# A change to a kernel

A Trainium2 kernel in raw Bass. Each change is traced through the code before it is run; then its result is given, and at the end why.

## The inputs

From the reference program:

~~~python
kernel_name = 'mk_flamingo_gated_d2_seqx_r8_786ae6'
~~~

The reference program's inputs, by name, type and shape:

~~~text
x: float32 [16, 56, 128]
ctx_1024: float32 [16, 1500, 128]
mask_BxS2_ff1: float32 [16, 1500]
mask_BxS2_if1: int32 [16, 1500]
g_xattn: float32 [2]
g_ffn: float32 [2]
L0_xattn_wq: float32 [128, 128]
L0_xattn_wk: float32 [128, 128]
L0_xattn_wv: float32 [128, 128]
L0_xattn_ln_gamma: float32 [128]
L0_xattn_ln_beta: float32 [128]
L0_xattn_dense_w: float32 [128, 128]
L0_xattn_dense_b: float32 [128]
L0_ffn_w_gate: float32 [512, 128]
L0_ffn_w_up: float32 [512, 128]
L0_ffn_w_down: float32 [128, 512]
L1_xattn_W_q: float32 [128, 128]
L1_xattn_b_q: float32 [128]
L1_xattn_W_k: float32 [128, 128]
L1_xattn_b_k: float32 [128]
L1_xattn_W_v: float32 [128, 128]
L1_xattn_b_v: float32 [128]
L1_xattn_W_o: float32 [128, 128]
L1_xattn_b_o: float32 [128]
L1_ffn_gate_w: float32 [8, 128]
L1_ffn_w1: float32 [512, 8, 128]
L1_ffn_b1: float32 [8, 512]
L1_ffn_w2: float32 [128, 8, 512]
L1_ffn_b2: float32 [8, 128]
~~~

## The kernel

This version passes the check below. Parts that the changes do not touch are left out, as marked.

~~~python
from contextlib import ExitStack
import concourse.bass as bass
from concourse import mybir
ALU = mybir.AluOpType
ACT = mybir.ActivationFunctionType
AX = mybir.AxisListType
F32 = mybir.dt.float32
BF16 = mybir.dt.bfloat16
I32 = mybir.dt.int32
B, S, D = 16, 56, 128
S2 = 1500
H, DK = 16, 8
T, TK = 12, 125
GT, NG = 4, 3
NT = B // 2
# ... lines 16 to 18 left out
INNER = 512
FC = INNER // 128
# ... lines 21 to 25 left out
KCW = S2 // KC
# ... lines 27 to 42 left out
KSW = NPAIR * S2 + 128 - TK
# ... lines 44 to 136 left out
def build(nc, xh, ctxT, m0, m1, gates, rows, bq, bk, wkv0, affine0, dense0, wg0, wu0, wd0, wq1, wk1, wv1, wo1,
          gatew, w1, b1, w2, b2, bv, ident_in, hmask_in, hmask1_in, pmask_in,
          rank_in, out):
    with ExitStack() as ctx:
# ... lines 141 to 143 left out
        def sem(name):
            if name not in sems:
                sems[name] = ctx.enter_context(nc.semaphore(name))
            return sems[name]
# ... lines 148 to 157 left out
        ident = sb("ident", [128, 128])
        identb = sb("identb", [128, 128], BF16)
        onesf = sb("onesf", [128, 128])
        hmask = sb("hmask", [128, H])
# ... lines 162 to 170 left out
        row = sb("row", [128, 4, D])
# ... lines 172 to 176 left out
        affine = sb("affine", [128, 2])
        eps_q = sb("eps_q", [128, NT])
        wq0_sb = sb("wq0_sb", [128, D])
        dense_sb = sb("dense_sb", [128, D])
# ... lines 181 to 186 left out
        em = sb("em", [128, B * T])
        emcat = sb("emcat", [128, B * T, 3])
        mi = sb("mi", [128, B * T], I32)
        keep = sb("keep", [128, B * T])
        kscale = sb("kscale", [128, B * T])
        kbias = sb("kbias", [128, B * T])
        kept = sb("kept", [128, B])
        anykept = sb("anykept", [128, B])
        cT = [sb(f"cT{n}", [128, S2]) for n in range(2)]
# ... lines 196 to 199 left out
        ss = sb("ss", [128, 2, 2 * GT])
        sdk = sb("sdk", [128, 2, 2 * GT])
        rk = sb("rk", [128, 2, GT, 4])
        arena = sb("arena", [128, 8264])
        KN = arena[:, 0:3072].rearrange("p (s t d) -> p s t d", s=6, t=GT)
        VN = arena[:, 3072:6216].rearrange("p (s t d) -> p s t d", s=6, t=GT)
        SQ = arena[:, 6216:8264].rearrange("p (s n) -> p s n", s=2)
        hT = arena[:, 0:2 * FC * B * S].rearrange("p (s c n) -> p s c n", s=2, c=FC)
        wgu = sb("wgu", [128, 2, INNER])
        wdn = sb("wdn", [128, FC, D])
# ... lines 210 to 232 left out
        KP = [[sb(f"KP{n}_{k}", [128, S2], BF16) for k in range(3)] for n in range(2)]
        krest = kvall[:, :, :].rearrange("p b n -> p (b n)")[:, 0:S2]
        QP = [sb(f"QP{k}", [128, 2, 128], BF16) for k in range(3)]
        QD = [[sb(f"QD{n}_{k}", [128, 2, S], BF16) for k in range(3)] for n in range(2)]
# ... lines 237 to 241 left out
        Vp = [sb(f"Vp{n}", [128, T, NPAIR, PW]) for n in range(2)]
# ... lines 243 to 254 left out
        w1_sb = [wgu[:, n, :] for n in range(2)]
# ... lines 256 to 261 left out
        pd = sb("pd", [128, NT])
        pgT = sb("pgT", [ND * E, 128])
        pgd = sb("pgd", [128, ND, E])
        xd = t0[:, 0:ND, :]
        ps = ctx.enter_context(nc.psum_tensor("ps", [128, 8, 512], F32))
        ps2 = ps[:, :, :].rearrange("p b n -> p (b n)")
        def bank4(k):
            return ps2[:, 512 * k:512 * k + 1024].rearrange("p (t d) -> p t d", t=NT)
        def nd_place(t):
            return (2, KVW * t) if t < 2 else ((t - 2) // 3, KVW * ((t - 2) % 3))
        mixed = nc.dram_tensor("mixed", (B, H * S, DK), F32, kind="Internal").ap()
        x_flat = nc.dram_tensor("x_flat", (B * S, D), F32, kind="Internal").ap()
        pg_flat = nc.dram_tensor("pg_flat", (B * S, E), F32, kind="Internal").ap()
        block = ctx.enter_context(nc.Block())
        def bc(ap, n, shape):
            return ap.unsqueeze(n).broadcast_to(shape)
        def x_of(n):
            return x[:].rearrange("p t d -> p (t d)")[:, bass.ds(n * D, D)]
        @block.sync
# ... lines 281 to 294 stand in the diff
                sp.dma_start(cT[par][:], ctxT[:, bass.ds(b * S2, S2)]).then_inc(sem(f"ctx0_in{par}"), 16)
            def pair0(i):
                first = isinstance(i, int) and i == 0
                for par in range(2):
                    if not (first and par == 0):
                        load_ctx0(2 * i + par, par, not first)
# ... lines 301 to 307 stand in the diff
                             (gw_sb[:], gatew), (b2_sb[:], b2)):
                sp.dma_start(dst, src).then_inc(sem("late_in"), 16)
            for par in range(2):
                sp.wait_ge(sem("y_ready"), NG * (B - 1 + par))
                sp.dma_start(cT[par][:], ctxT[:, S2 * par:S2 * par + S2]).then_inc(sem(f"ctx1_in{par}"), 16)
            def mix_out(tiles, done):
                for i in tiles:
                    for par in range(2):
                        sp.dma_start(mixed[2 * i + par].rearrange("(h s) e -> s h e", h=H),
                                     att[HALF * par:HALF * par + S, i, :].rearrange("s (h e) -> s h e", h=H)
                                     ).then_inc(sem(done), 16)
            def mix_in(tiles, done):
                for par in range(2):
                    sp.dma_start(att[HALF * par:HALF * par + S, tiles, :],
                                 mixed.rearrange("(i two) (s j) e -> two s i (j e)", two=2, s=S)[par][:, tiles, :]
                                 ).then_inc(sem(done), 16)
            sp.wait_ge(sem("att0_ready"), 1)
            mix_out(range(0, 2), "mix_out0")
            sp.wait_ge(sem("mix_out0"), 64)
# ... lines 327 to 331 left out
            def load_ctx1(at):
                w, par = 2 * at[0] + at[1], at[1]
                sp.wait_ge(sem("side_ready"), filled(prev(at), "V2"))
                sp.dma_start(cT[par][:], ctxT[:, bass.ds((w + 2) * S2, S2)]).then_inc(sem(f"ctx1_in{par}"), 16)
            def spread(rows, j):
                return rows[1 + j:128:STRIDE, :]
            def stack(b, par, first_pair):
                if first_pair:
                    sp.wait_ge(sem(f"ks{par}_ready"), 3 - par)
                else:
                    sp.wait_ge(sem("sc_ready"), T * (b - 1))
                sp.wait_ge(sem("kp3_ready"), b + 1)
                for j, part in enumerate(KEY_PART):
                    sp.dma_start(spread(KS[par], j)[:, 0:NPAIR * S2].rearrange("r (p n) -> r p n", p=NPAIR),
# ... lines 346 to 364 left out
                        sp.wait_ge(sem("h_ready"), 8 * (e - 1))
                    sp.dma_start(w1_sb[par], w1[:, bass.ds(e * INNER, INNER)]).then_inc(sem(f"w1_in{par}"), 16)
                    sp.dma_start(b1_sb[par][:], b1[:, bass.ds(e * FC, FC)]).then_inc(sem(f"b1_in{par}"), 16)
                    if not first:
                        sp.wait_ge(sem("down_ready"), 2 * (e - 1))
                    sp.dma_start(w2_sb[par], w2[:, bass.ds(e * INNER, INNER)]).then_inc(sem(f"w2_in{par}"), 16)
            experts(0)
            for ready, count, src, flat, dst, name in (("e_var", NT, x, x_flat, xd, "xd"),
                                                       ("pg_ready", 1, pg, pg_flat, pgd[:], "pgd")):
                sp.wait_ge(sem(ready), count)
                for par in range(2):
                    sp.dma_start(flat.rearrange("(i two s) d -> two s i d", two=2, s=S)[par],
                                 src[HALF * par:HALF * par + S, :, :]).then_inc(sem(name + "_out"), 16)
                sp.wait_ge(sem(name + "_out"), 32)
                sp.dma_start(dst, flat.rearrange("(t p) d -> p t d", p=128)).then_inc(sem(name + "_in"), 16)
            with sp.Fori(1, E // 2) as i:
                experts(i)
            sp.wait_ge(sem("moe_done"), 2 * E)
# ... lines 383 to 389 stand in the diff
                pe.wait_ge(sem("x_in"), 32)
                if half:
                    pe.wait_ge(sem("q0_in"), half)
                for t in range(4):
                    ins = nc.tensor.transpose(ps[:, bank, D * t:D * t + D], x[:, 4 * half + t, :], ident[:])
                ins.then_inc(sem("xT0_ps"), 1)
            def query_rows(half, bank):
                pe.wait_ge(sem("xT0_ready"), half + 1)
                for t in range(4 * half, 4 * half + 4):
                    ins = nc.tensor.matmul(ps[:, bank, D * (t % 4):D * (t % 4) + D], xT[:, D * t:D * t + D],
                                           wq0_sb[:], start=True, stop=True)
                ins.then_inc(sem("q0_ps"), 1)
            def turned_query(i, bank):
                pe.wait_ge(sem("qrow_ready"), i + 1)
                if bank == 6:
                    pe.wait_ge(sem("kv_read"), 2 * i + 1)
                nc.tensor.transpose(ps[:, bank, 0:D], xe[:], ident[:]).then_inc(sem("qT_ps"), 1)
            def y_group(b, par, g, first):
                n = NG * b + g
                if first:
                    pe.wait_ge(sem("wkv_ready" if g == 0 else "ctx0_in0"), 2 if g == 0 else 16)
                    if g == 0:
                        pe.wait_ge(sem("ctx0_first"), 16)
                else:
                    if g == 0:
                        pe.wait_ge(sem(f"ctx0_in{par}"), loads(b, par))
                    pe.wait_ge(sem("vn_ready"), n - 2)
                for t in range(GT):
                    c0 = (GT * g + t) * TK
                    ins = nc.tensor.matmul(ps2[0:TK, 1024 * g + 256 * t:1024 * g + 256 * t + 256],
                                           cT[par][:, c0:c0 + TK], wkv[:, 0:2, :].rearrange("p k d -> p (k d)"),
                                           start=True, stop=True)
                ins.then_inc(sem("y_ready"), 1)
            def kv_group(b, par, g, first, last):
                n = NG * b + g
                if g == 0 and first:
                    pe.wait_ge(sem("q0_in" if par else "wq0_ready"), 2 if par else 1)
                elif g == 0:
                    pe.wait_ge(sem("kv_read"), b - 1)
                    if par == 0:
                        pe.wait_ge(sem("qT_relu"), b // 2)
                pe.wait_ge(sem("kp_ready"), n + 1)
                if last:
                    pe.wait_ge(sem("vn_ready"), n + 1)
                s6 = NG * par + g
                for t in range(GT):
# ... lines 436 to 448 stand in the diff
                    bank, c = nd_place(t)
                    nc.tensor.matmul(ps[r:r + HALF, bank, c:c + KVW],
                                     qT[:, HALF * b:HALF * b + HALF], kvall[:, b, :], start=True, stop=True)
                    ins = nc.tensor.matmul(ps[r:r + HALF, bank, c:c + D],
                                           qk[:, HALF * b:HALF * b + HALF], hbeta[:], start=False, stop=True,
                                           skip_group_check=True)
                return ins
            def pair(i):
                first = isinstance(i, int) and i == 0
                last = isinstance(i, int) and i == B // 2 - 1
                for g in range(NG):
                    y_group(2 * i + 1, 1, g, False)
                    kv_group(2 * i, 0, g, first, last)
                    if first and g == 0:
                        query_rows(0, 7)
                    if first and g == 1:
                        turned_rows(1, 7)
                    if first and g == 2:
                        query_rows(1, 7)
                for g in range(NG):
                    if not last:
                        y_group(2 * i + 2, 0, g, False)
# ... lines 471 to 479 left out
            def chain(at, unit, n, bank):
# ... lines 481 to 488 left out
                if unit == "AT":
                    pe.wait_ge(sem("mix_in0" if n < 2 else "mix_in1"), 32)
                    return nc.tensor.transpose(ps[:, bank, 0:D], att[:, n, :], ident[:])
                if unit == "DE":
                    has_freed("AT")
                    return nc.tensor.matmul(ps[:, bank, 0:D], rowsT[:, z, :], dense_sb[:], start=True, stop=True)
                if unit == "XT":
                    pe.wait_ge(sem("xq_ready"), n + 1)
                    return nc.tensor.transpose(psb[:, 0:D], xqb[:, z, :], identb[:])
# ... lines 498 to 504 left out
                if unit == "HT":
                    pe.wait_ge(sem("hq_ready"), n + 1)
                    for c in range(FC):
                        ins = nc.tensor.transpose(psb[:, 128 * c:128 * c + 128], hqb[:, z, 128 * c:128 * c + 128],
                                                  identb[:])
# ... lines 510 to 518 left out
                if unit == "LT":
                    pe.wait_ge(sem("xn_ready"), n + 1)
                    return nc.tensor.transpose(ps[:, bank, 0:D], nrm[:, z, :], ident[:])
                has_freed("LT")
                return nc.tensor.matmul(ps[:, bank, 0:D], wq1_sb[:], rowsT[:, z, :], start=True, stop=True)
            def fill(at, unit, b, par):
# ... lines 525 to 528 left out
                if unit[0] == "K":
                    k = int(unit[1])
                    if k == 0:
                        if isinstance(b, int) and b == 0:
                            pe.wait_ge(sem("late_in"), LATE)
                        pe.wait_ge(sem(f"ctx1_in{par}"), loads(b, par))
                    ins = nc.tensor.matmul(ps[:, bank, 0:KCW], wk1_sb[:], cT[par][:, KCW * k:KCW * k + KCW],
                                           start=True, stop=True)
                elif unit[0] == "V":
                    g = int(unit[1])
                    for t in range(GT):
                        c0 = (GT * g + t) * TK
                        ins = nc.tensor.matmul(ps[0:TK, bank, 128 * t:128 * t + 128], cT[par][:, c0:c0 + TK],
# ... lines 542 to 552 left out
                elif unit == "SH":
                    pe.wait_ge(sem("mneg_ready"), b + 1)
                    for c in range(CH):
                        for k in range(2):
                            lo, hi = max(128 * c, HQ2 * k), min(128 * c + 128, HQ2 * k + HQ2)
                            if lo < hi:
                                r = ONES + 32 * k
                                ins = nc.tensor.matmul(ps[r:r + 1, bank, lo - HQ2 * k:hi - HQ2 * k],
                                                       mneg[:, c:c + 1], identb[:, lo - 128 * c:hi - 128 * c],
                                                       start=True, stop=True)
                elif unit == "OT":
                    pe.wait_ge(sem("o_ready"), b + 1)
                    wanted = ident[:].rearrange("p (q n) -> p q n", q=4)
                    for c in range(2):
                        for k in range(2):
                            lhs, at0 = O[:, PAIRW * c + S * k:PAIRW * c + S * k + S], OTW * (2 * c + k) + DK * (1 - k)
                            lo = (DK + 1) * k
                            ins = nc.tensor.matmul(ps[HALF * par:HALF * par + S, bank, at0:at0 + 4 * (DK + 1)],
                                                   lhs, wanted[:, :, lo:lo + DK + 1], start=True, stop=True)
                elif unit == "FT":
                    pe.wait_ge(sem("an_ready"), 2 * b + 2)
                    ins = nc.tensor.transpose(ps[:, bank, 0:D], an[:], ident[:])
                elif unit == "FO":
                    ins = nc.tensor.matmul(ps[:, bank, 0:D], anT[:], wo1_sb[:], start=True, stop=True)
                else:
                    pe.wait_ge(sem("xe_ready"), b + 1)
                    ins = nc.tensor.transpose(ps[:, bank, 0:D], xe[:], ident[:])
# ... lines 580 to 586 left out
            nc.tensor.matmul(ps[:, 3, 0:3], onesf[:], wabs[:], start=True, stop=True).then_inc(sem("wsum_ps"), 1)
            pe.wait_ge(sem("kept_ready"), 1)
            nc.tensor.matmul(ps[:, 7, 0:B], onesf[0:TK, :], kept[0:TK, :], start=True, stop=True)
# ... lines 590 to 606 left out
            def scores(at, t, k, first):
                b, par = 2 * at[0] + at[1], at[1]
                n = b * T + t
# ... lines 610 to 614 left out
                for p in range(4 * k, 4 * k + 4):
                    c0 = S2 * p + TK * t
# ... lines 617 to 621 left out
            def weigh(b, par, t, first):
                n = b * T + t
# ... lines 624 to 626 left out
                for p in range(NPAIR):
                    r, c = PW * (p % 4), PAIRW * (p // 4)
                    ins = nc.tensor.matmul(ps[r:r + PW, 7, c:c + PAIRW], Vp[par][0:TK, t, p, :],
                                           P[t % 2][0:TK, PAIRW * p:PAIRW * p + PAIRW],
                                           start=(t == 0 and p < 4), stop=(t == T - 1), skip_group_check=True)
                ins.then_inc(sem("pv_done"), 1)
            def window(at, first_pair):
# ... lines 634 to 642 left out
                for t in range(T):
# ... lines 644 to 649 left out
                    elif not first:
                        weigh(w - 1, 1 - par, T - 1, first_pair)
# ... lines 652 to 662 left out
            weigh(B - 1, 1, T - 1, False)
# ... lines 664 to 694 left out
            def second_biases():
                pe.wait_ge(sem("pgd_in"), 16)
                pe.wait_ge(sem("pg_ready"), 1)
                nc.tensor.transpose(ps[0:ND * E, 7, 0:128], pgd[:].rearrange("p t e -> p (t e)"),
                                    ident[:]).then_inc(sem("pgT_ps"), 1)
# ... lines 700 to 719 left out
        def _(act):
            def fill_ones(n, lo, hi):
                nc.scalar.copy(KSF[n][:, lo:hi], two_ones[:].broadcast_to([128, hi - lo])).then_inc(sem(f"ks{n}_ready"), 1)
# ... lines 723 to 734 left out
            def turned_rows(half, bank):
                act.wait_ge(sem("xT0_ps"), half + 1)
                nc.scalar.copy(xT[:, 512 * half:512 * half + 512], ps[:, bank, :]).then_inc(sem("xT0_ready"), 1)
# ... lines 738 to 747 left out
            def turned_query(i, bank):
                nc.scalar.activation(qT[:, bass.ds(D * i, D)], ps[:, bank, 0:D], ACT.Relu, scale=affine[:, 0:1],
                                     bias=affine[:, 1:2]).then_inc(sem("qT_relu"), 1)
# ... lines 751 to 764 left out
            def values(n, k):
                act.wait_ge(sem("kn_ready"), n + 1)
                act.wait_ge(sem("emc_ready"), n + 1)
                for t in range(GT):
# ... lines 769 to 779 left out
                nc.scalar.activation(qk[:, cols], qT[:, cols], ACT.Copy,
                                     scale=ks2[:, par:par + 1]).then_inc(sem("qk_ready"), 1)
            def pair(i):
                first = isinstance(i, int) and i == 0
                for par in range(2):
                    for g in range(NG):
                        k = NG * par + g
                        n = NG * (2 * i + par) + g
                        square(2 * i + par, par, g, first)
                        if first and k == 4:
                            query_rows(0, 7)
                        if first and k == 5:
                            turned_rows(1, 7)
                        if g == 0 and not first:
                            key_sums(2 * i + par - 2, par)
                        if k >= 4 and not first:
                            beta_queries(2 * i + k - 6, k - 4, i - 1)
                        if k == 2 and not first:
# ... lines 798 to 805 stand in the diff
                            act.wait_ge(sem("q_var"), i + 1)
                            if not first:
                                act.wait_ge(sem("qT_relu"), i)
# ... lines 809 to 821 stand in the diff
                                raised_query(i - 1)
                        if k == 5:
                            scaled_query(i)
            in_pairs(act, pair, B // 2)
            key_sums(B - 2, 0)
            values(NG * B - 1, SLOTS - 1)
            act.wait_ge(sem("qT_ps"), NT)
            turned_query(NT - 1, 3)
            act.wait_ge(sem("qT_relu"), NT)
            raised_query(NT - 1)
# ... lines 832 to 838 stand in the diff
                g = int(unit[1])
                act.wait_ge(sem("side_ready"), filled(at, unit))
                if g == 0 and not (fixed(b) and b < 2):
                    act.wait_ge(sem("pv_done"), T * (b - 1))
                nc.scalar.copy(Vp[par][0:TK, GT * g:GT * g + GT, :, 1:1 + 2 * DK],
                               ps[0:TK, bank_of(at, unit), :].rearrange("p (t j d) -> p t j d", t=GT, j=NPAIR)
                               ).then_inc(sem("side_free"), 1)
            def key_part1(at, unit, b, par):
                k = int(unit[1])
                act.wait_ge(sem("side_ready"), filled(at, unit))
                if k == 0 and not (fixed(b) and b == 0):
                    act.wait_ge(sem("kp3_ready"), b)
                cols = slice(KCW * k, KCW * k + KCW)
                nc.scalar.activation(krest[:, cols], ps[:, bank_of(at, unit), 0:KCW],
                                     ACT.Identity, bias=bk_sb[:]).then_inc(sem("side_free"), 1)
                act.wait_ge(sem("side_free"), emptied(at, unit))
                nc.scalar.copy(KP[par][0][:, cols], krest[:, cols]).then_inc(sem("kp1_ready"), 1)
            def key_part2(b, par):
# ... lines 857 to 901 left out
            def exponentials(b, par, t, first):
                n = b * T + t
# ... lines 904 to 907 left out
                src = ps[0:TK, 2 * (t % 2):2 * (t % 2) + 2, 0:HQ2]
                nc.scalar.activation(P[t % 2][0:TK, :].rearrange("p (k n) -> p k n", k=2), src, ACT.Exp,
                                     scale=kscale[0:TK, bass.ds(n, 1)],
                                     bias=kbias[0:TK, bass.ds(n, 1)]).then_inc(sem("p_ready"), 1)
            def take_sums(at, b):
                act.wait_ge(sem("pv_done"), T * (b + 1))
# ... lines 914 to 923 left out
            def pair1(i):
                for par in range(2):
                    w, at = 2 * i + par, (i, par)
                    has = units(at)
                    for t in range(T):
# ... lines 929 to 960 left out
                    if u == 0 and not first_pair:
                        act.wait_ge(sem("down_ready"), 2 * (e - 1))
                    nc.scalar.activation(hT[:, par, c, 8 * S * k:8 * S * k + 8 * S], ps[:, u % 4, 0:8 * S],
                                         ACT.Gelu_apprx_tanh,
                                         bias=b1_sb[par][:, c:c + 1]).then_inc(sem("h_ready"), 1)
            def pair2(i):
                for par in range(2):
                    inner(2 * i + par, par, isinstance(i, int) and i == 0)
            in_pairs(act, pair2, E // 2)
        @block.gpsimd
        def _(pool):
            for n in range(2):
                nc.gpsimd.memset(Vp[n][:], 0.0)
            for n in range(2):
                ins = nc.gpsimd.memset(QS[n], 0.0)
            ins.then_inc(sem("zeroed"), 1)
            pool.wait_ge(sem("zeroed"), 1)
            for n in range(2):
# ... lines 979 to 985 stand in the diff
                pool.wait_ge(sem("rk_ready"), n + 1)
                nc.gpsimd.tensor_tensor(VN[0:TK, k, :, D:D + 3], emcat[0:TK, bass.ds(b * T + GT * g, GT), :],
                                        rk[0:TK, k % 2, :, 1:4], ALU.mult).then_inc(sem("emc_ready"), 1)
                pool.wait_ge(sem("kn_ready"), n + 1)
                kn = KN[0:TK, k, :, :]
                nc.gpsimd.tensor_tensor(kn, kn, bc(row[0:TK, GAMMA, :], 1, [TK, GT, D]),
                                        ALU.mult).then_inc(sem("kg_ready"), 1)
                pool.wait_ge(sem("kg_ready"), n + 1)
                nc.gpsimd.tensor_tensor(kn, kn, bc(row[0:TK, BETA, :], 1, [TK, GT, D]),
                                        ALU.add).then_inc(sem("kb0_ready"), 1)
            def pair(i):
                for par in range(2):
                    for g in range(NG):
                        keys(2 * i + par, par, g, isinstance(i, int) and i == 0)
            in_pairs(pool, pair, B // 2)
            def key_part3(b, par):
                pool.wait_ge(sem("kp2_ready"), b + 1)
                nc.gpsimd.tensor_tensor(KP[par][2][:], krest, KP[par][1][:], ALU.subtract).then_inc(sem("kp3_ready"), 1)
            def parts(n):
                z = slot(n)
                pool.wait_ge(sem("qrest_ready"), n + 1)
                nc.gpsimd.tensor_tensor(QP[1][:, z, :], qrest[:, z, :], onesf[:], ALU.mult).then_inc(sem("qp1_ready"), 1)
# ... lines 1008 to 1010 left out
            def masked(par, n):
                z = slot(n)
                nc.gpsimd.tensor_tensor(Qb[par][:], bc(QP[0][:, z, HALF * par:HALF * par + S], 1, [128, H, S]),
                                        bc(hmask1[:], 2, [128, H, S]), ALU.mult).then_inc(sem("qb_ready"), 1)
            def queries(b, par, n, at):
# ... lines 1016 to 1022 left out
                for k in range(3):
                    ins = nc.gpsimd.tensor_tensor(QD[par][k][:], bc(QP[k][:, z, HALF * par:HALF * par + S], 1,
                                                                    [128, 2, S]),
                                                  bc(pmask[:], 2, [128, 2, S]), ALU.mult)
# ... lines 1027 to 1068 left out
                queries(2 * i + 3, 1, i + 1, (i, 0))
                if not first:
                    last_deviation(i - 1)
                if chained:
                    deviation(i + 2, 2)
            for i in range(LOOPED[0]):
                pair1(i)
            with pool.Fori(*LOOPED) as i:
                pair1(i)
            for i in range(LOOPED[1], B // 2 - 1):
                pair1(i)
            key_part3(B - 1, 1)
            last_deviation(NT - 2)
            last_deviation(NT - 1)
        @block.vector
        def _(dve):
            v = nc.vector
            steps = [0]
            def step(ins):
# ... lines 1088 to 1094 stand in the diff
            v.memset(two_ones[:], TWO_ONES)
            v.memset(an[:], 0.0).then_inc(sem("setup_done"), 1)
            v.memset(att[:], 0.0)
# ... lines 1098 to 1114 stand in the diff
            def query_weights():
                dve.wait_ge(sem("wkv_ready"), 3)
                dve.wait_ge(sem("wq0_sums"), 1)
                v.scalar_tensor_tensor(wq0_sb[:], ps[:, 6, 0:D], -1.0 / D, wkv[:, 2, :], ALU.mult,
                                       ALU.add).then_inc(sem("wq0_ready"), 1)
            def row_constants():
# ... lines 1121 to 1128 stand in the diff
                step(v.tensor_tensor(hbeta[:].rearrange("p (h d) -> p h d", h=H),
                                     row[:, BETA, :].rearrange("p (h d) -> p h d", h=H), hm3, ALU.mult))
            def query_of(i):
                return t0[:].rearrange("p t d -> p (t d)")[:, bass.ds(i * D, D)]
            def query_statistics(i, first):
                dve.wait_ge(sem("q0_in"), 1 if first else 2)
                v.bn_stats(stats[:, 0, :], query_of(i)).then_inc(sem("q_stat"), 1)
            def query_variance(i):
                dve.wait_ge(sem("q_stat"), i + 1)
                v.memset(spare[:], 0.0)
                v.bn_aggr(mv[:, 0, :], stats[:, 0, :]).then_inc(sem("q_var"), 1)
            def query_scale(i):
                dve.wait_ge(sem("q_std"), i + 1)
                v.reciprocal(rstd[:, 0:1], sd[:, 0:1]).then_inc(sem("q_rstd"), 1)
            def norms(n, k):
                dve.wait_ge(sem("sq_ready"), n + 1)
                v.tensor_reduce(ss[0:TK, k % 2, :], SQ[0:TK, k % 2, :].rearrange("p (j d) -> p j d", d=D),
                                AX.X, ALU.add).then_inc(sem("ss_ready"), 1)
            def keys(b, n, k, first_pair):
# ... lines 1148 to 1155 left out
                dve.wait_ge(sem("kv_done"), n + 1)
                y = ps2[0:TK, 1024 * g:1024 * g + 1024].rearrange("p (t n) -> p t n", t=GT)[:, :, 0:D]
                v.tensor_tensor(KN[0:TK, k, :, :], y, bc(r[:, :, 0], 2, [TK, GT, D]),
                                ALU.mult).then_inc(sem("kn_ready"), 1)
            def relu(n, k):
                dve.wait_ge(sem("kb0_ready"), n + 1)
                kn = KN[0:TK, k, :, :]
                v.tensor_scalar(kn, kn, 0.0, EPS_IN, ALU.max, ALU.add).then_inc(sem("kp_ready"), 1)
            def state(b, par):
                dve.wait_ge(sem("kv_done"), NG * (b + 1) + SLOTS)
                dve.wait_ge(sem("ks2_ready"), b + 1)
                kv = ps[:, 6 + par, :]
                v.tensor_tensor(kvall[:, bass.ds(b, 1), 0:D], kv[:, 0:D].unsqueeze(1), gmask[:].unsqueeze(1), ALU.mult)
                v.tensor_tensor(kvall[:, bass.ds(b, 1), D:KVW], hmask[:].unsqueeze(1),
                                bc(kv[:, D + 1:D + 2], 1, [128, 1, H]), ALU.mult).then_inc(sem("kv_read"), 1)
            def pair(i):
                first = isinstance(i, int) and i == 0
                for par in range(2):
                    b = 2 * i + par
# ... lines 1175 to 1186 stand in the diff
                        if k == 2 and not first:
                            query_statistics(i, first)
                        if first and k == 5:
                            dve.wait_ge(sem("eps_q"), 1)
# ... lines 1191 to 1200 stand in the diff
                            query_scale(i)
            in_pairs(dve, pair, B // 2)
# ... lines 1203 to 1208 stand in the diff
                return ps[:, bank, c:c + KVW]
            def normalise(tiles):
                for t in tiles:
                    ins = v.tensor_scalar(xn[:, t, 0:H], nd(t)[:, D:KVW], EPS_IN, None, ALU.add)
                step(ins)
                lo, hi = tiles[0], tiles[-1] + 1
                step(v.reciprocal(xn[:, lo:hi, H:2 * H], xn[:, lo:hi, 0:H]))
                for t in tiles:
                    ins = v.tensor_tensor(att[:, t, :].rearrange("p (h d) -> p h d", h=H),
                                          nd(t)[:, 0:D].rearrange("p (h d) -> p h d", h=H),
                                          bc(xn[:, t, H:2 * H], 2, [128, H, DK]), ALU.mult)
                ins.then_inc(sem("att0_ready"), 1)
            dve.wait_ge(sem("nd_ready"), 1)
            normalise(range(0, 2))
            state(B - 1, 1)
            def add_beta(lo, hi):
                step(v.tensor_tensor(x[:, lo:hi, :], x[:, lo:hi, :], bc(bmask[:], 1, [128, hi - lo, D]), ALU.add))
            dve.wait_ge(sem("late_in"), LATE)
            v.tensor_scalar(bvb[:], onesf[:], bv_sb[:], None, ALU.mult)
            v.tensor_reduce(wabs[:, 0:2], wgu[:], AX.X, ALU.add, apply_absolute_value=True)
            v.tensor_reduce(wabs[:, 2:3], wdn[:].rearrange("p c n -> p (c n)"), AX.X, ALU.add,
                            apply_absolute_value=True).then_inc(sem("wabs_ready"), 1)
            step(v.tensor_scalar(keep[0:TK, :], mi[0:TK, :], 0.0, None, ALU.not_equal))
# ... lines 1232 to 1234 left out
            v.tensor_scalar(gmask[:], row[:, GAMMA, :], th[:, 0:1], None, ALU.mult)
            step(v.tensor_scalar(bmask[:], row[:, BETA, :], th[:, 0:1], None, ALU.mult))
# ... lines 1237 to 1242 left out
            step(v.tensor_scalar(wmean[:], ps[:, 3, 0:3], 1.0 / (INNER * D), 1e-5, ALU.mult, ALU.max))
            step(v.reciprocal(wscale[:], wmean[:]))
            v.tensor_scalar(wg2[:, 0:1], wmean[:, 0:1], 0.5, None, ALU.mult)
            v.tensor_scalar(wg2[:, 2:3], wmean[:, 2:3], th[:, 2:3], None, ALU.mult)
            for k in range(2):
                ins = v.tensor_scalar(wgu[:, k, :], wgu[:, k, :], wscale[:, k:k + 1], ROUND, ALU.mult, ALU.add)
            step(ins)
            v.tensor_scalar(wg2[:, 1:2], wg2[:, 0:1], wmean[:, 1:2], None, ALU.mult)
            step(v.tensor_scalar(wgu[:], wgu[:], ROUND, -1.0, ALU.subtract, ALU.max))
            v.tensor_scalar(wgub[:], wgu[:], 1.0, None, ALU.min).then_inc(sem("wq_ready"), 1)
            def masks():
                v.tensor_scalar(kscale[0:TK, :], keep[0:TK, :], SCALE, None, ALU.mult)
                step(v.tensor_scalar(keep[0:TK, :], keep[0:TK, :], 1.0, None, ALU.subtract))
                v.tensor_tensor(kbias[0:TK, :].rearrange("p (b t) -> p b t", b=B),
                                keep[0:TK, :].rearrange("p (b t) -> p b t", b=B),
                                bc(anykept[0:TK, :], 2, [TK, B, T]), ALU.mult).then_inc(sem("kb_ready"), 1)
            def down_weights():
                step(v.tensor_scalar(wdn[:], wdn[:], wscale[:, 2:3], ROUND, ALU.mult, ALU.add))
                step(v.tensor_scalar(wdn[:], wdn[:], ROUND, -1.0, ALU.subtract, ALU.max))
                v.tensor_scalar(wdnb[:], wdn[:], 1.0, None, ALU.min).then_inc(sem("wd_ready"), 1)
            def output_bias():
                step(v.tensor_tensor(bmask[:], ps[:, 7, 128:128 + D], row[:, B_O, :], ALU.add))
# ... lines 1265 to 1267 left out
            def statistics(n, j, src):
                z = slot(n)
                v.bn_stats(stats[:, z, :], src).then_inc(sem("c_stat"), 1)
# ... lines 1271 to 1284 left out
            def dense(at, n):
                z = slot(n)
                name, = names(n, "DE")
                src, free = opened(at, name)
                v.tensor_tensor(lin[:, z, :], src, row[:, DENSE_B, :], ALU.add).then_inc(free, 1)
# ... lines 1290 to 1303 left out
            def row_steps(n, j, src):
                z = slot(n)
                v.tensor_reduce(amax[:, z:z + 1], src, AX.X, ALU.max,
# ... lines 1307 to 1330 left out
            def gate(at, n):
                z = slot(n)
                name, = names(n, "G")
                src, free = opened(at, name)
                dve.wait_ge(sem("tanh_ready"), n + 1)
                v.scalar_tensor_tensor(silu[:, z, :], silu[:, z, :], 1.0, src, ALU.add, ALU.mult).then_inc(free, 1)
            def hidden(at, n):
                z = slot(n)
                name, before_it = names(n, "U", "G")
                src, free = opened(at, name)
                closed(at if before_it in units(at) else prev(at), before_it)
                dve.wait_ge(sem("cgu_ready"), n + 1)
                v.scalar_tensor_tensor(silu[:, z, :], src, cd[:, z:z + 1], silu[:, z, :], ALU.mult,
# ... lines 1344 to 1357 left out
            def second_sum(at, n):
                z = slot(n)
                name, = names(n, "DN")
                src, free = opened(at, name)
                dve.wait_ge(sem("cd_ready"), n + 1)
                v.scalar_tensor_tensor(x_of(n), src, cd[:, z:z + 1], x_of(n), ALU.mult, ALU.add).then_inc(free, 1)
# ... lines 1364 to 1371 left out
            def query_parts(at, n):
                z = slot(n)
                name, = names(n, "Q1")
                src, free = opened(at, name)
                dve.wait_ge(sem("qp0_ready"), n + 1)
                v.scalar_tensor_tensor(qrest[:, z, :], src, bq_sb[:], QP[0][:, z, :], ALU.add,
# ... lines 1378 to 1407 left out
            def empty(at, unit, b, par):
# ... lines 1409 to 1415 left out
                elif unit == "SH":
                    if not (fixed(b) and b < 2):
                        dve.wait_ge(sem("sc_ready"), T * (b - 1))
# ... lines 1419 to 1423 left out
            def heads(at, b, par):
# ... lines 1425 to 1432 left out
                dst = an[r, :].rearrange("p (c q k d) -> p k c q d", c=2, q=4, k=2)
                rd = rden[r, :, :].rearrange("p (c k) q -> p k c q", c=2)
                for k in range(2):
                    lo = (DK + 1) * (1 - k)
                    src = four[:, k::2, lo:lo + 4 * (DK + 1)].rearrange("p c (q n) -> p c q n", q=4)[:, :, :, 0:DK]
                    ins = v.tensor_tensor(dst[:, k], src, bc(rd[:, k], 3, [S, 2, 4, DK]), ALU.mult)
# ... lines 1439 to 1540 left out
            step(v.tensor_reduce(pm[:], lg, AX.X, ALU.max))
            v.tensor_tensor(pr[:], lg, bc(pm[:], 2, full3), ALU.subtract).then_inc(sem("logit_ready"), 1)
            dve.wait_ge(sem("pexp_ready"), 1)
            step(v.tensor_reduce(pd[:], pr[:], AX.X, ALU.add))
            step(v.reciprocal(pd[:], pd[:]))
            step(v.tensor_tensor(pr[:], pr[:], bc(pd[:], 2, full3), ALU.mult))
            step(v.tensor_copy(pc[:], pr[:]))
            for k in range(2):
                step(v.tensor_reduce(pm[:], pc[:], AX.X, ALU.max))
                step(v.tensor_tensor(ph[:], pc[:], bc(pm[:], 2, full3), ALU.is_equal))
                step(v.tensor_tensor(ph[:], ph[:], rank[:], ALU.mult))
                step(v.tensor_reduce(pm[:], ph[:], AX.X, ALU.max))
                step(v.tensor_tensor(ph[:], rank[:], bc(pm[:], 2, full3), ALU.is_equal))
                if k == 0:
                    step(v.tensor_copy(pg[:], ph[:]))
                    step(v.scalar_tensor_tensor(pc[:], ph[:], -2.0, pc[:], ALU.mult, ALU.add))
            step(v.tensor_tensor(pg[:], pg[:], ph[:], ALU.add))
            step(v.tensor_tensor(pg[:], pg[:], pr[:], ALU.mult))
# ... lines 1559 to 1581 left out
def _layout(v):
# ... lines 1583 to 1590 left out
    order = np.arange(D).reshape(NPAIR, 2 * DK).T.reshape(D)
# ... lines 1592 to 1594 left out
    mask = lambda m: m.reshape(B, T, TK).transpose(2, 0, 1).reshape(TK, B * T)
    return {
        "xh": xh,
        "ctxT": v["ctx_1024"].reshape(B * S2, D).T,
        "m0": mask(v["mask_BxS2_ff1"]),
        "m1": mask(v["mask_BxS2_if1"]),
        "gates": rep(np.concatenate([v["g_xattn"], v["g_ffn"]])),
        "rows": rep(np.stack([v["L0_xattn_ln_gamma"], v["L0_xattn_ln_beta"], v["L0_xattn_dense_b"],
# ... lines 1603 to 1607 left out
        "affine0": np.stack([v["L0_xattn_ln_gamma"], v["L0_xattn_ln_beta"]], axis=1),
        "dense0": v["L0_xattn_dense_w"],
        "wg0": v["L0_ffn_w_gate"].T,
        "wu0": v["L0_ffn_w_up"].T,
        "wd0": v["L0_ffn_w_down"].T.reshape(FC, 128, D).transpose(1, 0, 2),
        "wq1": v["L1_xattn_W_q"][order].T,
        "wk1": v["L1_xattn_W_k"][order].T,
        "wv1": v["L1_xattn_W_v"].T,
        "wo1": v["L1_xattn_W_o"].T,
        "gatew": v["L1_ffn_gate_w"].T,
        "w1": v["L1_ffn_w1"].transpose(2, 1, 0).reshape(D, E * INNER),
        "b1": v["L1_ffn_b1"].reshape(E * FC, 128).T,
# ... lines 1620 to 1622 left out
        "hmask_in": np.repeat(np.eye(H, dtype=f), DK, axis=0),
# ... lines 1624 to 1639 left out
~~~

## The check

Each version is built for the chip and then run in the instruction-level simulator with its race detector on. The run must end, and the outputs must be finite and agree with the reference within bounds. A version can fail by a data race, a semaphore race, a deadlock, NaN or inf, wrong values, a read of memory that it has not written, or a refusal by the build. The simulator fills memory that was never written with NaN and refuses most reads of bytes that still belong to an earlier tile.

## Change 1, to the kernel above

~~~diff
--- before.py
+++ after.py
@@ -281,14 +281,14 @@
         def _(sp):
             sp.dma_start(wkv[:], wkv0).then_inc(sem("wkv_in"), 16)
             sp.dma_start(cT[0][:, 0:GT * TK], ctxT[:, 0:GT * TK]).then_inc(sem("ctx0_first"), 16)
+            sp.dma_start(row[:, 0:2, :], rows[:, 0:2, :]).then_inc(sem("row_in"), 16)
+            sp.dma_start(hmask[:], hmask_in).then_inc(sem("row_in"), 16)
+            sp.dma_start(em[0:TK, :], m0).then_inc(sem("em_in"), 16)
+            sp.dma_start(cT[0][:, GT * TK:S2], ctxT[:, GT * TK:S2]).then_inc(sem("ctx0_in0"), 16)
             sp.dma_start(x[:], xh).then_inc(sem("x_in"), 16)
             sp.dma_start(ident[:], ident_in).then_inc(sem("x_in"), 16)
-            sp.dma_start(em[0:TK, :], m0).then_inc(sem("em_in"), 16)
-            sp.dma_start(cT[0][:, GT * TK:S2], ctxT[:, GT * TK:S2]).then_inc(sem("ctx0_in0"), 16)
-            sp.dma_start(row[:], rows).then_inc(sem("setup_in"), 16)
-            sp.dma_start(hmask[:], hmask_in).then_inc(sem("setup_in"), 16)
+            sp.dma_start(affine[:], affine0).then_inc(sem("setup_in"), 16)
             sp.dma_start(gate_sb[:], gates).then_inc(sem("setup_in"), 16)
-            sp.dma_start(affine[:], affine0).then_inc(sem("setup_in"), 16)
             def load_ctx0(b, par, wait):
                 if wait:
                     sp.wait_ge(sem("y_ready"), NG * (b - 1))
@@ -301,7 +301,7 @@
             pair0(0)
             with sp.Fori(1, B // 2) as i:
                 pair0(i)
-            for dst, src in ((dense_sb[:], dense0), (wgu[:, 0, :], wg0), (wgu[:, 1, :], wu0), (wdn[:], wd0),
+            for dst, src in ((row[:, 2:4, :], rows[:, 2:4, :]), (dense_sb[:], dense0), (wgu[:, 0, :], wg0), (wgu[:, 1, :], wu0), (wdn[:], wd0),
                              (mi[0:TK, :], m1), (hmask1[:], hmask1_in), (pmask[:], pmask_in),
                              (bv_sb[:], bv), (bq_sb[:], bq), (bk_sb[:], bk), (wq1_sb[:], wq1), (wk1_sb[:], wk1),
                              (wv1_sb[:], wv1), (wo1_sb[:], wo1), (rank[:], rank_in),
@@ -383,7 +383,7 @@
             sp.dma_start(out.rearrange("b s d -> (b s) d").rearrange("(t p) d -> p t d", p=128),
                          xd).then_inc(sem("out_done"), 16)
             sp.wait_ge(sem("out_done"), 16)
-        LATE = 17 * 16
+        LATE = 18 * 16
         @block.tensor
         def _(pe):
             def turned_rows(half, bank):
@@ -436,13 +436,19 @@
                     ins = nc.tensor.matmul(ps[:, 6 + par, 0:D + 2], KN[0:TK, s6, t, :], VN[0:TK, s6, t, 0:D + 2],
                                            start=(g == 0 and t == 0), stop=(g == NG - 1 and t == GT - 1))
                 ins.then_inc(sem("kv_done"), 1)
+            def warm(count):
+                for _ in range(count):
+                    nc.tensor.matmul(ps[:, 7, 0:D], onesf[:], onesf[:], start=True, stop=True)
             pe.sem_inc(sem("kv_done"), SLOTS)
+            pe.wait_ge(sem("ones_ready"), 1)
+            warm(8)
             y_group(0, 0, 0, True)
             pe.wait_ge(sem("wkv_ready"), 3)
             nc.tensor.matmul(ps[:, 6, 0:D], onesf[:], wkv[:, 2, :], start=True, stop=True).then_inc(sem("wq0_sums"), 1)
+            warm(3)
             y_group(0, 0, 1, True)
+            y_group(0, 0, 2, True)
             turned_rows(0, 7)
-            y_group(0, 0, 2, True)
             def numerators(batches):
                 for b in batches:
                     t, r = b // 2, HALF * (b % 2)
@@ -798,8 +804,6 @@
                             act.wait_ge(sem("qT_ps"), i)
                         if not (first and k < 1):
                             values(n - 1, (k - 1) % SLOTS)
-                        if first and k == 1:
-                            turned_rows(0, 7)
                         if k == 2 and not first:
                             turned_query(i - 1, 6)
                         if k == 3 and not first:
@@ -809,13 +813,15 @@
                         if k == 5 and not first:
                             act.wait_ge(sem("q_rstd"), i + 1)
                         deviation(n, k)
+                        if first and k == 1:
+                            turned_rows(0, 7)
                         if first and k == 5:
                             act.wait_ge(sem("eps_q"), 1)
                             act.wait_ge(sem("q_var"), 1)
                             query_deviation(i)
                             query_rows(1, 7)
                             act.wait_ge(sem("q_rstd"), 1)
-                            act.wait_ge(sem("setup_in"), 64)
+                            act.wait_ge(sem("setup_in"), 32)
                         elif k == 3 and not first:
                             query_deviation(i)
                             if not first:
@@ -832,7 +838,7 @@
             beta_queries(B - 2, 0, NT - 1)
             key_sums(B - 1, 1)
             beta_queries(B - 1, 1, NT - 1)
-            act.wait_ge(sem("setup_in"), 64)
+            act.wait_ge(sem("setup_in"), 32)
             nc.scalar.activation(th[:], gate_sb[:], ACT.Tanh).then_inc(sem("th_ready"), 1)
             fill_ones(0, FILLED[1], KSW // 2 + 1)
             def values1(at, unit, b, par):
@@ -979,7 +985,12 @@
                 nc.gpsimd.memset(Vp[n][:, :, :, 0:1], 1.0)
                 ins = nc.gpsimd.memset(Vp[n][:, :, :, 1 + 2 * DK:2 + 2 * DK], 1.0)
             ins.then_inc(sem("filled"), 1)
-            pool.wait_ge(sem("setup_in"), 64)
+            pool.wait_ge(sem("em_in"), 16)
+            two = bc(em[0:TK, :], 2, [TK, B * T, 2])
+            nc.gpsimd.tensor_tensor(emcat[0:TK, :, 0:3:2], two, two, ALU.mult)
+            nc.gpsimd.tensor_copy(emcat[0:TK, :, 1], em[0:TK, :]).then_inc(sem("em_ready"), 1)
+            pool.wait_ge(sem("em_ready"), 1)
+            pool.wait_ge(sem("row_in"), 32)
             def keys(b, par, g, first):
                 n, k = NG * b + g, NG * par + g
                 pool.wait_ge(sem("kv_done"), n + 1)
@@ -1088,7 +1099,7 @@
                 steps[0] += 1
                 ins.then_inc(sem("dve_step"), 1)
                 dve.wait_ge(sem("dve_step"), steps[0])
-            v.memset(onesf[:], 1.0)
+            v.memset(onesf[:], 1.0).then_inc(sem("ones_ready"), 1)
             v.memset(eps_ln[:], EPS_LN)
             v.memset(eps_in[:], EPS_IN)
             v.memset(mhalf[:], -0.5)
@@ -1098,17 +1109,13 @@
             v.memset(rk[:], 1.0)
             dve.wait_ge(sem("wkv_in"), 16)
             v.tensor_reduce(wkv_mean[:], wkv[:], AX.X, ALU.add, negate=True).then_inc(sem("wkv_sums"), 1)
-            dve.wait_ge(sem("em_in"), 16)
-            two = bc(em[0:TK, :], 2, [TK, B * T, 2])
-            v.tensor_tensor(emcat[0:TK, :, 0:3:2], two, two, ALU.mult)
-            v.tensor_copy(emcat[0:TK, :, 1], em[0:TK, :]).then_inc(sem("em_ready"), 1)
-            def row_statistics():
+            def row_statistics(lo, hi):
                 dve.wait_ge(sem("x_in"), 32)
-                for t in range(NT):
+                for t in range(lo, hi):
                     ins = v.bn_stats(stats[:, t, :], x[:, t, :])
                 ins.then_inc(sem("x_stat"), 1)
             def row_variances():
-                dve.wait_ge(sem("x_stat"), 1)
+                dve.wait_ge(sem("x_stat"), 2)
                 for t in range(NT):
                     ins = v.bn_aggr(mv[:, t, :], stats[:, t, :])
                 ins.then_inc(sem("x_var"), 1)
@@ -1121,8 +1128,7 @@
                 dve.wait_ge(sem("x_var"), 1)
                 v.tensor_scalar(eps_q[:], mv[:, :, 1], EPS_LN, EPS_IN, ALU.add, ALU.mult).then_inc(sem("eps_q"), 1)
             def head_masks():
-                dve.wait_ge(sem("setup_in"), 64)
-                step(v.tensor_copy(identb[:], ident[:]))
+                dve.wait_ge(sem("row_in"), 32)
                 hm3 = bc(hmask[:], 2, [128, H, DK])
                 v.tensor_tensor(gmask[:].rearrange("p (h d) -> p h d", h=H),
                                 row[:, GAMMA, :].rearrange("p (h d) -> p h d", h=H), hm3, ALU.mult)
@@ -1175,12 +1181,13 @@
                     for g in range(NG):
                         n, k = NG * b + g, NG * par + g
                         if first and k == 0:
-                            row_statistics()
+                            head_masks()
+                        if first and k == 2:
+                            relu(0, 0)
                         norms(n, k)
                         if first and k == 0:
                             query_weights()
-                            row_variances()
-                        if not (first and k < 2):
+                        if not (first and k < 3):
                             relu(n - 2, (k - 2) % SLOTS)
                         if g == 0 and not first:
                             state(b - 2, par)
@@ -1191,10 +1198,12 @@
                             query_statistics(i, first)
                             query_variance(i)
                         keys(b, n, k, first)
-                        if first and k == 0:
+                        if first and k in (1, 2):
+                            row_statistics(NT // 2 * (k - 1), NT // 2 * k)
+                        if first and k == 3:
+                            row_variances()
+                        if first and k == 4:
                             row_constants()
-                        if first and k == 3:
-                            head_masks()
                         if k == 2 and not first:
                             query_variance(i)
                         if k == (5 if first else 4):
@@ -1203,6 +1212,7 @@
             last = NG * B - 1
             relu(last - 1, SLOTS - 2)
             state(B - 2, 0)
+            v.tensor_copy(identb[:], ident[:])
             relu(last, SLOTS - 1)
             def nd(t):
                 bank, c = nd_place(t)
~~~

### Trace

1. The diff, hunk by hunk.
- SP prologue: `row[:, 0:2, :]` and `hmask` now signal `row_in` (2 x 16); `em` and the rest of `cT[0]` go before `x` and `ident`; `affine` and `gate_sb` remain on `setup_in`.
- SP late list: gains `row[:, 2:4, :]`; `LATE` becomes 18*16.
- PE: `warm` writes bank 7 from `onesf`, 8 and 3 times; `turned_rows(0, 7)` follows `y_group(0, 0, 2)`.
- ACT: `turned_rows(0, 7)` follows `deviation(1, 1)`; two `setup_in` waits become 32.
- Pool: builds `emcat` from `em`, then waits `em_ready` and `row_in`.
- DVE: `ones_ready`; the `emcat` code goes; row statistics split into halves, `x_stat` target 2; `head_masks` at k 0, variances at 3, `row_constants` at 4; `relu(0, 0)` before `norms(2)`; `identb` copied after the pair loops.

2. Counts. `setup_in` has `affine` and `gate_sb`: 16+16 = 32, and ACT waits for 32 before `scaled_query(0)` and before the Tanh of `gate_sb`. `row_in` has two DMAs, 32, and both waiters ask for 32. The old late list is dense, wgu twice, wdn, mi, hmask1, pmask, bv, bq, bk, wq1, wk1, wv1, wo1, rank, gw, b2: 17. One more makes 18, equal to `LATE`. All these targets are full totals, so partial DMA increments cannot satisfy them early.

3. Who reads the late half of `row`? `_layout` stacks gamma, beta, dense_b first. Printed early users are GAMMA and BETA in Pool `keys` and `head_masks`. `DENSE_B` and `B_O` are read by DVE after `dve.wait_ge(sem("late_in"), LATE)`. The index constants are in omitted lines, but the stack order agrees with 0 and 1. The late DMA writes other bytes than the Pool reads in the loop.

4. Does warming race on PSUM bank 7 or on `onesf`? PE waits `ones_ready` 1, attached to the memset of `onesf`. The warm matmuls cover columns 0 to 127 of bank 7 with `start=True`. The next bank 7 writer is `turned_rows(0, 7)` on PE itself; the Trainium skill page on PSUM states that matmuls complete in program order. ACT reads bank 7 only after `xT0_ps` 1, incremented by the last transpose. Bank 6, read by DVE `query_weights`, is not touched by `warm(3)`. y groups use banks 0-1, 2-3, 4-5. No collision arises.

5. Can the moved transposes form a cycle? PE's first three y groups wait only for loads and `wkv_ready`, then `turned_rows` waits `x_in` 32. ACT: square(0), deviation(0), square(1), values(0), deviation(1), then `xT0_ps` 1. values(0) needs `kn_ready` 1 and `emc_ready` 1. DVE supplies kn after norms(0), query_weights and keys(0); Pool supplies emc after `rk_ready` 1. PE's pre-increment of `kv_done` by SLOTS lets both start. PE then runs y_group n=3, needing `vn_ready` 1 from values(0), and kv_group(0), needing `kp_ready` 1. DVE at k 1 does norms(1), keys(1), statistics of tiles 0 to 3, then relu(0) at k 2. That relu needs only Pool's kb0 for n=0, and Pool needs kn 0 and `row_in`. No wait points forward.

6. Continue the trip. norms(2) needs square(2), which follows ACT's `turned_rows`; its PE producer has no dependence on norms(2). At k 3 relu(1) gives `kp_ready` 2. Square(3) needs y 3, already issued before kv_group(0). Square(4) needs y_group n=4, which needs `vn_ready` 2 from values(1) at ACT k 2. ACT then reaches k 4, drains query row half 0, and PE's `turned_rows(1, 7)` gets `q0_in` 1. PE half 1 query rows complete after ACT k 5's transpose drain, and ACT waits q_var 1 before draining them. DVE k 5 obtains `q0_in` 1 and supplies that variance. The first pass proceeds.

7. Is any relu skipped or doubled? First pair: k 2 calls relu(0), k 3 gives 1, k 4 gives 2, k 5 gives 3. The middle pair i=3 has n=18 to 23 and gives 16 to 21. The tail gives 46 and 47. Each appears once. Moving relu(0) ahead of norms(2) still puts Pool's emc for n=0 before keys(2) rewrites the even `rk` slot.

8. Statistics. k 1 covers range(0, 4), k 2 range(4, 8), each incrementing `x_stat`; variances wait 2 at k 3, when all eight tiles are present. `eps_q` is computed at k 4 behind `x_var` 1. DVE waits `eps_q` 1 at k 5 before `query_variance` replaces `mv[:, 0, :]`, and ACT waits for it before `query_deviation(0)`. `stats[:, 0, :]` is replaced by the query only after its aggregation is complete.

9. `head_masks` at k 0 reads `row[:, 0:2]` and `hmask` behind `row_in` 32. `state` first reads `gmask` in the second pair, long after the `step` wait on the same queue. `dve_step` targets follow the Python counter in emission order, and `head_masks` emits once.

10. `emcat` on Pool: both operations are SBUF only, partitions 0 to 124, fp32, and read `em` after `em_in` 16. They write disjoint columns {0,2} and {1}. The second carries `em_ready`; the wait orders the following VN multiply behind it. ACT's values wait `emc_ready`, hence come after `emcat`. Does DVE still read `em` without its removed wait? Printed `norms`, `relu` and the end of `keys` do not; lines 1148 to 1155 are left out. `rk`, not `em`, feeds the printed multiply there, and an `em_ready` wait in omitted lines would still be met at 1.

11. `identb` loses its `step` and its early place. The source `ident` was covered on DVE by `x_in` 32 in the first statistics call. Printed readers are XT, HT and SH on PE, behind `xq_ready`, `hq_ready` and `mneg_ready`, all in the layer stages after this copy. The DVE queue is strict FIFO and later incrementing DVE instructions such as `relu(last)` follow the copy. The passing setup likewise leaves eps memsets to a later signal. `wanted` and the query transposes use the fp32 `ident`. No printed early reader remains.

12. Weighing: counts agree, the first pair has no cycle, and PSUM ownership is kept. The riskiest new access is the Pool construction of `emcat`; it closes with `pool.wait_ge(sem("em_in"), 16)` and `pool.wait_ge(sem("em_ready"), 1)`, then `emc_ready` for ACT. Residual doubt rests on omitted DVE key lines. The forecast is a pass.

Verdict before the run: it passes the check (chance of passing: 86 in 100).

### Result

The version passed the check. It also gave the right result on a Trainium2 chip.

## Why change 1 passed

A near version failed with a semaphore race:

~~~text
SemaphoreRace: DVE (I-8895) waits for semaphore $109 late_in >= 272, which can be met by SP (I-92) (incremented it to 16), SP (I-93) (incremented it to 32), SP (I-94) (incremented it to 48), SP (I-95) (incremented it to 64), SP (I-96) (incremented it to 80), SP (I-97) (incremented it to 96), SP (I-98) (incremented it to 112), SP (I-99) (incremented it to 128), SP (I-100) (incremented it to 144), SP (I-101) (incremented it to 160), SP (I-102) (incremented it to 176), SP (I-103) (incremented it to 192), SP (I-104) (incremented it to 208), SP (I-105) (incremented it to 224), SP (I-106) (incremented it to 240), SP (I-107) (incremented it to 256), SP (I-108) (incremented it to 272) and also by SP [cut]
~~~

From that version to this one:

~~~diff
--- before.py
+++ after.py
@@ -384,5 +384,5 @@
                          xd).then_inc(sem("out_done"), 16)
             sp.wait_ge(sem("out_done"), 16)
-        LATE = 17 * 16
+        LATE = 18 * 16
         @block.tensor
         def _(pe):
~~~

The place where this change could most easily have broken is the count on `late_in`. The load of `row` was split: `row[:, 0:2, :]` now signals `row_in`, and `(row[:, 2:4, :], rows[:, 2:4, :])` joins the late list, where each DMA adds 16. The passing code had 17 late DMAs; the new list has 18, for a total of 288, and `LATE = 18 * 16` is that total.

The near version differs only in `LATE = 17 * 16`. Its message shows DVE waiting for `late_in >= 272`, which can be met by seventeen SP DMAs, I-92 to I-108, "and also by" a different subset of SP increments; the rest is cut, and that subset likely includes the eighteenth late DMA. With eighteen DMAs in flight, 272 does not say which have landed. The Trainium skill page on DMA says the same of increments: DMAs do not complete in issue order, and an intermediate value does not tell which bytes are there. The deciding rule, that a wait must not be one that can also be met by an increment it did not count, when that increment is ordered neither after the wait nor after the increments it counted, comes from the check and the message. At 288 every increment is needed, so PE's wait before `wk1_sb` and DVE's before `bv_sb`, `wgu` and `row[:, DENSE_B, :]` cover all late bytes.

The trace in hindsight. The forecast was right. Step 2 decided it: it counted 17 old late DMAs, added one, matched 18*16, and noted that full totals "cannot satisfy them early". Step 3 placed the late rows' printed readers, `DENSE_B` and `B_O`, behind that wait. Step 12 named the `emcat` build on Pool as riskiest; the near version's failure lies in the late count instead, which step 2 had already closed. Steps 3, 10 and 11 rested partly on left-out lines: the row index constants, the start of DVE `keys`, and other possible readers of `identb`. The pass settles those doubts for the simulator, and the run reported on a Trainium2 chip gave the right result.

To carry over. When a DMA is added to a list whose transfers all increment one semaphore and are ordered neither among themselves nor after the waits on it, recount the list and check that every wait on it asks for the new full total, since a smaller target can be met by different subsets of the transfers.
